# A change to a kernel

A Trainium2 kernel in raw Bass. Each change is traced through the code before it is run; then its result is given, and at the end why.

## The inputs

From the reference program:

~~~python
kernel_name = 'mk_seq_postln_d1_jaxref_r8_5ef821'
~~~

The reference program's inputs, by name, type and shape:

~~~text
L0_attn_x: float32 [4, 256, 256]
L0_attn_wq: float32 [256, 256]
L0_attn_wk: float32 [32, 256]
L0_attn_wv: float32 [32, 256]
L0_attn_wo: float32 [256, 256]
L0_attn_bq: float32 [256]
L0_attn_bk: float32 [32]
L0_attn_bv: float32 [32]
L0_ffn_router_w: float32 [8, 256]
L0_ffn_gate_up_proj: float32 [8, 256, 1024]
L0_ffn_down_proj: float32 [8, 512, 256]
L0_ffn_shared_gate_w: float32 [256, 512]
L0_ffn_shared_up_w: float32 [256, 512]
L0_ffn_shared_down_w: float32 [512, 256]
~~~

## The kernel

This version passes the check below. Parts that the changes do not touch are left out, as marked.

~~~python
import numpy as np
import concourse.bass as bass
from concourse import mybir
from contextlib import ExitStack
FP32 = mybir.dt.float32
FP32R = mybir.dt.float32r
BF16 = mybir.dt.bfloat16
U32 = mybir.dt.uint32
I32 = mybir.dt.int32
ALU = mybir.AluOpType
ACT = mybir.ActivationFunctionType
AX = mybir.AxisListType
P = 128
B, L, E = 4, 256, 256
T = B * L
NT = T // P
KE = E // P
HQ, HKV, D = 16, 2, 16
HALF = D // 2
HR = HQ + HKV
NQKV = (HQ + 2 * HKV) * D
NX, F = 8, 512
KF = F // P
TT = L // P
PAIRS = HQ // 2
NP = B * PAIRS
NG = NP // 2
GB = HQ // 4
CAP = 256
NSLOT = NX * CAP
THETA = 10000.0
EPS = 1e-5
MASKED = -1.0e30
WSET = KE * 2 * F + KF * E
NSETS = 1 + NX
SHARED_BLOCKS = T // CAP
NB = SHARED_BLOCKS + NX
RAW = 3
RING = 3
EARLY = 2
QUARTER = WSET // 4
def misc_uses():
    slots = [[] for _ in range(NP + 1)]
# ... lines 44 to 55 left out
            slots[at + 6] += [("wo", b - 1, 0)]
    first = [("proj", 0, 0), ("proj", 0, 1)] + [("qT", 0, i) for i in range(4)] + [("kT", 0, 0)]
    slots[NP] = [("otr", B - 1, 0), ("otr", B - 1, 1), ("onT", B - 1, 0), ("wo", B - 1, 0)]
    order = first + [u for s in slots for u in s]
    return first, slots, {u: i for i, u in enumerate(order)}
def set_of(block):
    return 0 if block < SHARED_BLOCKS else block - SHARED_BLOCKS + 1
def last_block(s):
    return SHARED_BLOCKS - 1 + s
def part_of(part):
    return slice(0, KE * 2 * F) if part == 0 else slice(KE * 2 * F, WSET)
def quarter(q, half=None):
    if half is None:
        return slice(q * QUARTER, (q + 1) * QUARTER)
    return slice(q * QUARTER + half * QUARTER // 2, q * QUARTER + (half + 1) * QUARTER // 2)
def split_steps():
    steps = {}
    for s in range(EARLY, NSETS):
        free = 0 if s < RING else last_block(s - RING) + 1
        for q in range(4):
            steps.setdefault(divmod(free * KF + 1 + q, KF), []).append((s, q))
    return steps
def raw_loaded(s):
    return 16 * sum(3 if r == 0 else 2 for r in range(s % RAW, s + 1, RAW))
def split_count(s, q):
    return 4 * (s - EARLY) + q + 1
def program(nc, x, xT, wqkvT, bqkv, woT, rwT, wgu, wd, swg, swu, swd, cosq, sinq, cf, cb, out):
    first_uses, slot_uses, use_at = misc_uses()
    split_at = split_steps()
    xs_dram = nc.dram_tensor("xs_dram", (NSLOT, E), FP32).ap()
    ys_dram = nc.dram_tensor("ys_dram", (NSLOT, E), FP32).ap()
    ctx = ExitStack()
    with ctx:
        def sb(name, shape, dt=FP32):
            return ctx.enter_context(nc.sbuf_tensor(name, shape, dt))
        def sem(name):
            return ctx.enter_context(nc.semaphore(name))
# ... lines 93 to 100 left out
        r1 = sb("r1", [P, NT, E])
        rw_s = sb("rw_s", [P, KE, NX])
        rw_r = sb("rw_r", [P, KE, 2, NX], FP32R)
        stats = sb("stats", [P, NT, 6])
        mv = sb("mv", [P, NT, 2])
# ... lines 106 to 113 left out
        score = sb("score", [P, NT])
# ... lines 115 to 128 left out
        def early(name, shape, dt=FP32):
            return attention.enter_context(nc.sbuf_tensor(name, shape, dt))
# ... lines 131 to 150 left out
        oT_s = early("oT_s", [P, GB, L])
        on = early("on", [P, TT, HQ, D])
        onT_s = early("onT_s", [P, TT, KE, P])
        attention.close()
        x1T_h = sb("x1T_h", [P, KE, T], FP32R)
        x1T_l = sb("x1T_l", [P, KE, T], FP32R)
        x1s = sb("x1s", [P, 2, E])
        w_h += [sb(f"w_h{i}", [P, WSET], FP32R) for i in range(EARLY, RING)]
        w_l += [sb(f"w_l{i}", [P, WSET], FP32R) for i in range(EARLY, RING)]
        xs = sb("xs", [P, 2, TT, E])
        ys = sb("ys", [P, 2, TT, E])
        xsT_h = sb("xsT_h", [P, 2, KE, CAP], FP32R)
        xsT_l = sb("xsT_l", [P, 2, KE, CAP], FP32R)
# ... lines 164 to 167 left out
        y_sh = sb("y_sh", [P, NT, E])
        back = sb("back", [P, NT, E])
        bank = [ctx.enter_context(nc.psum_tensor(f"bank{i}", [P, 512], FP32)) for i in range(8)]
        SCORES, PT, OT, MISC = [0, 2], [4, 5], 6, 7
# ... lines 172 to 176 left out
        raw_in = [sem(f"raw_in{i}") for i in range(RAW)]
# ... lines 178 to 190 left out
        x1T_full, x1T_high, x1T_low = sem("x1T_full"), sem("x1T_high"), sem("x1T_low")
        rw_ready = sem("rw_ready")
        logits_full, onehot_ready, rank_full = sem("logits_full"), sem("onehot_ready"), sem("rank_full")
        top_ready, score_ready, slot_ready = sem("top_ready"), sem("score_ready"), sem("slot_ready")
        scaled, zeroed = sem("scaled"), sem("zeroed")
        zero_rows = sem("zero_rows")
        scattered = [sem("scattered0"), sem("scattered1")]
        w_high, w_low_dve, w_low_pool = sem("w_high"), sem("w_low_dve"), sem("w_low_pool")
        early_high, early_low = sem("early_high"), sem("early_low")
        xs_in = [sem("xs_in0"), sem("xs_in1")]
        xsT_full, xsT_high, xsT_low = sem("xsT_full"), sem("xsT_high"), sem("xsT_low")
        gu_full, gate_ready, h_ready, h_high, h_low = (
            sem("gu_full"), sem("gate_ready"), sem("h_ready"), sem("h_high"), sem("h_low"))
        y_full, y_sh_ready, ys_ready = sem("y_full"), sem("y_sh_ready"), sem("ys_ready")
        ys_out = [sem("ys_out0"), sem("ys_out1")]
        got = [sem(f"got{t}") for t in range(NT)]
        var2, std2, done = sem("var2"), sem("std2"), sem("done")
        stored = sem("stored")
        over_ready, over_full, n_over_ready = sem("over_ready"), sem("over_full"), sem("n_over_ready")
        back_zero = sem("back_zero")
        o_w, o_rows, o_xT_full, o_xT, o_gu, o_gate, o_h, o_y, o_sum = (
            sem("o_weights"), sem("o_rows"), sem("o_xT_full"), sem("o_xT"), sem("o_gate_up"),
            sem("o_gate"), sem("o_h"), sem("o_y"), sem("o_sum"))
        block = ctx.enter_context(nc.Block())
        def gu(par, high, f, k, up):
            w = (w_h if high else w_l)[par][:, 0:KE * 2 * F].rearrange("p (k n) -> p k n", k=KE)
            return w[:, k, up * F + f * P:up * F + (f + 1) * P]
        def down(par, high, f):
            w = (w_h if high else w_l)[par][:, KE * 2 * F:].rearrange("p (f n) -> p f n", f=KF)
            return w[:, f, :]
        def overflow(eng):
            eng.wait_ge(n_over_ready, 1)
            return eng.If(eng.value_load(n_over[0:1, 0:1], min_val=0, max_val=T) > 0)
        @block.sync
        def _(sp):
# ... lines 226 to 229 left out
            sp.dma_start(wo_s[:, :, :], woT.rearrange("(k p) n -> p k n", p=P)).then_inc(ld_w, 16)
            sp.dma_start(r1[:, :, :], x.rearrange("(t p) e -> p t e", p=P)).then_inc(ld_r, 16)
            sp.dma_start(rw_s[:, :, :], rwT.rearrange("(k p) n -> p k n", p=P)).then_inc(ld_r, 16)
            sp.wait_ge(zeroed, 1)
# ... lines 234 to 237 left out
            def load_set(s):
                if s >= RAW:
                    if s - RAW < EARLY:
                        sp.wait_ge(early_low, 4 * (s - RAW) + 4)
                    else:
                        sp.wait_ge(w_low_dve, split_count(s - RAW, 3))
                        sp.wait_ge(w_low_pool, split_count(s - RAW, 3))
                r = w_raw[:, s % RAW, :]
                g, d = r[:, 0:KE * 2 * F].rearrange("p (k n) -> p k n", k=KE), r[:, KE * 2 * F:]
                if s == 0:
                    sp.dma_start(g[:, :, 0:F], swg.rearrange("(k p) n -> p k n", p=P)).then_inc(raw_in[0], 16)
                    sp.dma_start(g[:, :, F:], swu.rearrange("(k p) n -> p k n", p=P)).then_inc(raw_in[0], 16)
                    src = swd
                else:
                    sp.dma_start(g, wgu[s - 1].rearrange("(k p) n -> p k n", p=P)).then_inc(raw_in[s % RAW], 16)
                    src = wd[s - 1]
                sp.dma_start(d.rearrange("p (f n) -> p f n", f=KF),
                             src.rearrange("(f p) n -> p f n", p=P)).then_inc(raw_in[s % RAW], 16)
            for s in range(RAW):
                load_set(s)
            for s in range(RAW, 4):
                load_set(s)
            for n in range(SHARED_BLOCKS, NB):
                e = n - SHARED_BLOCKS
                if e == 0:
                    sp.wait_ge(scattered[0], 16 * (NT // 2))
                    sp.wait_ge(scattered[1], 16 * (NT // 2))
                if e >= 2:
                    sp.wait_ge(xsT_full, e - 1)
                sp.dma_start(xs[:, e % 2, :, :],
                             xs_dram[e * CAP:(e + 1) * CAP, :].rearrange("(t p) d -> p t d", p=P)
                             ).then_inc(xs_in[e % 2], 16)
                if e + 4 < NSETS:
                    load_set(e + 4)
                if e >= 1:
                    sp.wait_ge(ys_ready, e)
                    sp.dma_start(ys_dram[(e - 1) * CAP:e * CAP, :].rearrange("(t p) d -> p t d", p=P),
                                 ys[:, (e - 1) % 2, :, :]).then_inc(ys_out[(e - 1) % 2], 16)
            sp.wait_ge(ys_ready, NX)
            sp.dma_start(ys_dram[(NX - 1) * CAP:, :].rearrange("(t p) d -> p t d", p=P),
                         ys[:, (NX - 1) % 2, :, :]).then_inc(ys_out[(NX - 1) % 2], 16)
            with overflow(sp):
                with sp.Fori(0, NX) as e:
                    sp.wait_ge(o_sum, e * SHARED_BLOCKS + 1)
                    g, d = w_raw[:, 0, part_of(0)], w_raw[:, 0, part_of(1)]
                    sp.dma_start(g.rearrange("p (k n) -> p k n", k=KE),
                                 wgu[bass.ds(e, 1)].rearrange("a (k p) n -> p (a k) n", p=P)).then_inc(o_w, 16)
                    sp.dma_start(d.rearrange("p (f n) -> p f n", f=KF),
                                 wd[bass.ds(e, 1)].rearrange("a (f p) n -> p (a f) n", p=P)).then_inc(o_w, 16)
            for t in range(NT):
                sp.wait_ge(done, t + 1)
                sp.dma_start(out[t * P:(t + 1) * P, :], back[:, t, :]).then_inc(stored, 16)
            sp.wait_ge(stored, 16 * NT)
        @block.gpsimd
        def _(pool):
# ... lines 293 to 297 left out
            def split_early(s, q):
                c = quarter(q)
                pool.wait_ge(raw_in[s], raw_loaded(s))
                pool.tensor_scalar(w_h[s][:, c], w_raw[:, s, c], 1.0, None, ALU.mult).then_inc(early_high, 1)
                pool.wait_ge(early_high, 4 * s + q + 1)
                pool.tensor_tensor(w_l[s][:, c], w_raw[:, s, c], w_h[s][:, c].bitcast(FP32),
                                   ALU.subtract).then_inc(early_low, 1)
            early_quarters = [(s, q) for s in range(EARLY) for q in range(4)]
            for b in range(B):
                for t in range(TT):
# ... lines 308 to 312 left out
                    pool.tensor_tensor(rot_s[:, t, :, 0, :], qk[:, :, 1, :], sin_s[:, t, :, 0, :],
                                       ALU.mult).then_inc(rope_sin, 1)
                    pool.tensor_tensor(rot_s[:, t, :, 1, :], qk[:, :, 0, :], sin_s[:, t, :, 1, :],
                                       ALU.mult).then_inc(rope_sin, 1)
                    if b >= 2:
                        pool.wait_ge(pv_done, GB * (b - 1))
# ... lines 319 to 324 left out
            def split_low(s, q):
                pool.wait_ge(w_high, split_count(s, q))
                c = quarter(q, 1)
                pool.tensor_tensor(w_l[s % RING][:, c], w_raw[:, s % RAW, c],
                                   w_h[s % RING][:, c].bitcast(FP32), ALU.subtract).then_inc(w_low_pool, 1)
            pool.wait_ge(slot_ready, 1)
            pool.wait_ge(zero_rows, 16 * NX * TT)
            for t in range(NT):
                pool.wait_ge(scaled, t + 1)
                pool.indirect_dma_start(xs_dram, bass.IndirectOffsetOnAxis(ap=slot_u[:, t:t + 1], axis=0),
                                        x1s[:, t % 2, :], None, bounds_check=NSLOT - 1,
                                        oob_is_err=False).then_inc(scattered[t % 2], 16)
            pool.wait_ge(x1T_full, 1)
            pool.memset(back[:, :, :], 0.0).then_inc(back_zero, 1)
            for s in range(EARLY, NSETS):
                for q in range(4):
                    split_low(s, q)
            pool.wait_ge(back_zero, 1)
            pool.wait_ge(ys_out[0], 16 * (NX // 2))
            pool.wait_ge(ys_out[1], 16 * (NX // 2))
            for t in range(NT):
                pool.indirect_dma_start(back[:, t, :], None, ys_dram,
                                        bass.IndirectOffsetOnAxis(ap=slot_u[:, t:t + 1], axis=0),
                                        bounds_check=NSLOT - 1, oob_is_err=False).then_inc(got[t], 16)
        @block.scalar
        def _(act):
# ... lines 351 to 356 left out
            def high_parts(b, t):
                i = b * TT + t
                act.wait_ge(rope_sum, i + 1)
                if b:
                    act.wait_ge(misc_full, use_at[("kT", b - 1, 0)] + 1)
                act.activation(q4[:, t, :, 0:2, :], rot[:, t, 0:HQ, :].unsqueeze(2).broadcast_to((P, HQ, 2, D)),
                               ACT.Copy).then_inc(q_high, 1)
                act.activation(k4[:, t, :, :, 0, :], rot[:, t, HQ:, :].unsqueeze(2).broadcast_to((P, HKV, 4, D)),
                               ACT.Copy).then_inc(q_high, 1)
            def exps(p):
                b, u = divmod(p, PAIRS)
                act.wait_ge(max_ready, 2 * p + 2)
                if p >= 2:
                    act.wait_ge(pt_full, 2 * (p - 1))
                s = SCORES[p % 2]
                for j in range(2):
                    h = 2 * u + j
                    for t, src, dst in ((1, bank[s][:, j * L:(j + 1) * L], probs[:, p % 2, j, 0:L]),
                                        (0, bank[s + 1][:, j * P:(j + 1) * P], probs[:, p % 2, j, L:L + P])):
                        act.activation(dst, src, ACT.Exp, bias=negmax[:, b, t, h:h + 1],
                                       accum_out=denom[:, b, t, h:h + 1]).then_inc(exp_ready, 1)
# ... lines 378 to 401 left out
            def o_evac(g):
                act.wait_ge(pv_done, g + 1)
                if g >= GB:
                    act.wait_ge(misc_full, use_at[("otr", g // GB - 1, 1)] + 1)
                act.activation(oT_s[:, g % GB, :], bank[OT][:, 0:L], ACT.Copy).then_inc(o_ev, 1)
# ... lines 407 to 429 left out
            def split_high(s, q):
                act.wait_ge(raw_in[s % RAW], raw_loaded(s))
                if s >= RING:
                    act.wait_ge(y_full, last_block(s - RING) + 1)
                c = quarter(q)
                act.activation(w_h[s % RING][:, c], w_raw[:, s % RAW, c], ACT.Copy).then_inc(w_high, 1)
            act.wait_ge(var_ready, 1)
            act.activation(std[:, :], mv[:, :, 1], ACT.Sqrt).then_inc(std_ready, 1)
            for c in range(NT // 2):
                act.wait_ge(x1T_full, c + 1)
# ... lines 440 to 442 left out
            act.wait_ge(top_ready, 1)
            act.activation(score[:, :], top[:, :], ACT.Sigmoid).then_inc(score_ready, 1)
            def silu(n, f):
                i = n * KF + f
                act.wait_ge(gu_full, i + 1)
                if i >= 2:
                    act.wait_ge(h_ready, i - 1)
                act.activation(gate[:, i % 2, :], bank[4 + i % 4][:, 0:CAP], ACT.Silu).then_inc(gate_ready, 1)
            def h_split(n, f):
                i = n * KF + f
                act.wait_ge(h_ready, i + 1)
                if n >= 2:
                    act.wait_ge(y_full, n - 1)
                act.activation(hT_h[:, n % 2, f, :], hT[:, i % 2, :], ACT.Copy).then_inc(h_high, 1)
            def xs_high(e):
                act.wait_ge(xsT_full, e + 1)
                if e >= 2:
                    act.wait_ge(gu_full, (SHARED_BLOCKS + e - 1) * KF)
                act.activation(xsT_h[:, e % 2, :, :], bank[2 + e % 2][:, :].rearrange("p (k q) -> p k q", k=KE),
                               ACT.Copy).then_inc(xsT_high, 1)
            def ys_copy(e):
                n = SHARED_BLOCKS + e
                act.wait_ge(y_full, n + 1)
                if e >= 2:
                    act.wait_ge(ys_out[e % 2], 16 * (e // 2))
                act.activation(ys[:, e % 2, :, :].rearrange("p t d -> p (t d)"), bank[n % 2][:, :],
                               ACT.Copy).then_inc(ys_ready, 1)
            for n in range(NB):
                for f in range(KF):
                    silu(n, f)
                    if f:
                        h_split(n, f - 1)
                    if f == 1 and n > SHARED_BLOCKS:
                        e = n - 1 - SHARED_BLOCKS
                        ys_copy(e)
                    if f == 3 and n + 1 >= SHARED_BLOCKS and n + 1 < NB:
                        xs_high(n + 1 - SHARED_BLOCKS)
                    for s, q in split_at.get((n, f), []):
                        split_high(s, q)
                h_split(n, KF - 1)
            ys_copy(NX - 1)
            with overflow(act):
                with act.Fori(0, NX * SHARED_BLOCKS) as i:
                    for f in range(KF):
                        act.wait_ge(o_gu, i * KF + f + 1)
                        act.wait_ge(o_h, i * KF + f + 1)
                        act.activation(gate[:, 0, :], bank[4][:, 0:CAP], ACT.Silu).then_inc(o_gate, 1)
            act.wait_ge(var2, 1)
            act.activation(std[:, :], mv[:, :, 1], ACT.Sqrt).then_inc(std2, 1)
        @block.vector
        def _(dve):
            links = [0]
            def link(ins):
                links[0] += 1
                ins.then_inc(dve_link, 1)
                dve.wait_ge(dve_link, links[0])
            def low_parts(b, t):
                i = b * TT + t
                dve.wait_ge(q_high, 2 * i + 2)
                dve.tensor_tensor(q4[:, t, :, 2:4, :], rot[:, t, 0:HQ, :].unsqueeze(2).broadcast_to((P, HQ, 2, D)),
                                  q4[:, t, :, 0:2, :].bitcast(FP32), ALU.subtract).then_inc(q_low, 1)
                dve.tensor_tensor(k4[:, t, :, :, 1, :], rot[:, t, HQ:, :].unsqueeze(2).broadcast_to((P, HKV, 4, D)),
                                  k4[:, t, :, :, 0, :].bitcast(FP32), ALU.subtract).then_inc(q_low, 1)
# ... lines 506 to 558 left out
            def maxes(p):
                b, u = divmod(p, PAIRS)
                dve.wait_ge(scores_full, p + 1)
                s = SCORES[p % 2]
                dve.reduce_max(negmax[:, b, 1, 2 * u:2 * u + 2], bank[s][:, :].rearrange("p (h k) -> p h k", h=2),
                               AX.X, negate=True).then_inc(max_ready, 1)
                dve.reduce_max(negmax[:, b, 0, 2 * u:2 * u + 2],
                               bank[s + 1][:, 0:2 * P].rearrange("p (h k) -> p h k", h=2),
                               AX.X, negate=True).then_inc(max_ready, 1)
# ... lines 568 to 604 left out
            def split_low(s, q):
                dve.wait_ge(w_high, split_count(s, q))
                c = quarter(q, 0)
                dve.tensor_tensor(w_l[s % RING][:, c], w_raw[:, s % RAW, c],
                                  w_h[s % RING][:, c].bitcast(FP32), ALU.subtract).then_inc(w_low_dve, 1)
# ... lines 610 to 635 left out
            link(dve.reduce_sum(over[:, :], place[:, :, :], AX.X))
            link(dve.tensor_tensor(over[:, :], slot_f[:, :], over[:, :], ALU.is_ge))
            dve.tensor_copy(over_b[:, :], over[:, :]).then_inc(over_ready, 1)
            link(dve.scalar_tensor_tensor(out=slot_f[:, :], in0=over[:, :], scalar=float(NSLOT),
                                          in1=slot_f[:, :], op0=ALU.mult, op1=ALU.add))
            dve.tensor_copy(slot_u[:, :], slot_f[:, :]).then_inc(slot_ready, 1)
            dve.tensor_tensor(over_mask[:, :, :], onehot[:, :, :],
                              over[:, :].unsqueeze(2).broadcast_to((P, NT, NX)), ALU.mult)
            dve.wait_ge(over_full, 1)
            link(dve.reduce_sum(n_over_f[:, :], bank[3][:, NT * NX:NT * NX + NT], AX.X))
            dve.tensor_copy(n_over[:, :], n_over_f[:, :]).then_inc(n_over_ready, 1)
            dve.wait_ge(score_ready, 1)
            def scale_rows(t):
                if t >= 2:
                    dve.wait_ge(scattered[t % 2], 16 * (t // 2))
                dve.tensor_scalar(x1s[:, t % 2, :], r1[:, t, :], score[:, t:t + 1], None,
                                  ALU.mult).then_inc(scaled, 1)
            def h_product(n, f):
                i = n * KF + f
                dve.wait_ge(gate_ready, i + 1)
                if i >= 2:
                    dve.wait_ge(h_high, i - 1)
                    dve.wait_ge(h_low, i - 1)
                dve.tensor_tensor(hT[:, i % 2, :], bank[4 + i % 4][:, CAP:2 * CAP], gate[:, i % 2, :],
                                  ALU.mult).then_inc(h_ready, 1)
            def h_rest(n, f):
                i = n * KF + f
                dve.wait_ge(h_high, i + 1)
                dve.tensor_tensor(hT_l[:, n % 2, f, :], hT[:, i % 2, :], hT_h[:, n % 2, f, :].bitcast(FP32),
                                  ALU.subtract).then_inc(h_low, 1)
            def xs_low(e):
                dve.wait_ge(xsT_high, e + 1)
                dve.tensor_tensor(xsT_l[:, e % 2, :, :], bank[2 + e % 2][:, :].rearrange("p (k q) -> p k q", k=KE),
                                  xsT_h[:, e % 2, :, :].bitcast(FP32), ALU.subtract).then_inc(xsT_low, 1)
            rows = 0
            for n in range(NB):
                for f in range(KF):
                    h_product(n, f)
                    if f:
                        h_rest(n, f - 1)
                    if f == 1 and 1 <= n <= SHARED_BLOCKS:
                        dve.wait_ge(y_full, n)
                        dve.tensor_tensor(y_sh[:, (n - 1) * TT:n * TT, :],
                                          bank[(n - 1) % 2][:, :].rearrange("p (t e) -> p t e", t=TT),
                                          r1[:, (n - 1) * TT:n * TT, :], ALU.add).then_inc(y_sh_ready, 1)
                    if f == 3 and n + 1 >= SHARED_BLOCKS and n + 1 < NB:
                        xs_low(n + 1 - SHARED_BLOCKS)
                    if rows < NT:
                        scale_rows(rows)
                        rows += 1
                    for s, q in split_at.get((n, f), []):
                        split_low(s, q)
                h_rest(n, KF - 1)
            with overflow(dve):
                dve.sem_inc(o_h, 1)
                dve.sem_inc(o_sum, 1)
                with dve.Fori(0, NX) as e:
                    with dve.Fori(0, SHARED_BLOCKS) as c:
                        i = e * SHARED_BLOCKS + c
                        for t in range(TT):
                            dve.tensor_scalar(xs[:, 0, t, :],
                                              r1[:, bass.ds(c * TT + t, 1), :].rearrange("p a e -> p (a e)"),
                                              score[:, bass.ds(c * TT + t, 1)], None, ALU.mult
                                              ).then_inc(o_rows, 1)
                        dve.wait_ge(o_xT_full, i + 1)
                        dve.tensor_copy(xsT_o, bank[2][:, :].rearrange("p (k c) -> p k c", k=KE)
                                        ).then_inc(o_xT, 1)
                        for f in range(KF):
                            dve.wait_ge(o_gate, i * KF + f + 1)
                            dve.tensor_tensor(hT_o[:, f, :], bank[4][:, CAP:2 * CAP], gate[:, 0, :],
                                              ALU.mult).then_inc(o_h, 1)
                        dve.wait_ge(o_y, i + 1)
                        for t in range(TT):
                            rows = y_sh[:, bass.ds(c * TT + t, 1), :].rearrange("p a e -> p (a e)")
                            last = dve.scalar_tensor_tensor(
                                out=rows, in0=bank[0][:, t * E:(t + 1) * E],
                                scalar=over_mask[:, bass.ds(c * TT + t, 1), bass.ds(e, 1)].rearrange("p a b -> p (a b)"),
                                in1=rows, op0=ALU.mult, op1=ALU.add)
                        last.then_inc(o_sum, 1)
                        dve.wait_ge(o_sum, i + 2)
            for t in range(NT):
                dve.wait_ge(got[t], 16)
                link(dve.tensor_tensor(y_sh[:, t, :], y_sh[:, t, :], back[:, t, :], ALU.add))
                link(dve.bn_stats(stats[:, t, :], y_sh[:, t, :]))
                link(dve.bn_aggr(mv[:, t, :], stats[:, t, :]))
            dve.tensor_scalar(mv[:, :, 1], mv[:, :, 1], EPS, None, ALU.add).then_inc(var2, 1)
            dve.wait_ge(std2, 1)
            link(dve.reciprocal(rstd[:, :], std[:, :]))
            for t in range(NT):
                dve.tensor_scalar(back[:, t, :], y_sh[:, t, :], mv[:, t, 0:1], rstd[:, t:t + 1],
                                  ALU.subtract, ALU.mult).then_inc(done, 1)
        @block.tensor
        def _(pe):
            def scores(p):
# ... lines 730 to 744 left out
                pe.matmul(bank[s + 1][:, 0:2 * P].rearrange("p (h k) -> p h k", h=2), ident_b, mask2,
                          start=False, stop=True).then_inc(scores_full, 1)
            def transpose_probs(p, j):
                pe.wait_ge(exp_ready, 4 * p + 2 * j + 2)
                if p:
                    pe.wait_ge(pt_ev[j], p)
                pr = probs[:, p % 2, j, :]
                for dst, src in ((0, L), (P, 0), (2 * P, P)):
                    last = pe.transpose(bank[PT[j]][:, dst:dst + P], pr[:, src:src + P], ident)
                last.then_inc(pt_full, 1)
# ... lines 755 to 848 left out
                              start=(k == 0), stop=False)
                for k in range(KE):
                    last = pe.matmul(o[:, 0:NX], x1T_l[:, k, t * P:(t + 1) * P], rw_r[:, k, 0, :],
                                     start=False, stop=(k == KE - 1))
            last.then_inc(logits_full, 1)
            def products(n):
                if n < SHARED_BLOCKS:
                    c = slice(n * CAP, (n + 1) * CAP)
                    return [(x1T_h[:, k, c], x1T_l[:, k, c]) for k in range(KE)]
                e = n - SHARED_BLOCKS
                return [(xsT_h[:, e % 2, k, :], xsT_l[:, e % 2, k, :]) for k in range(KE)]
            def weights(s, q):
                if s < EARLY:
                    pe.wait_ge(early_low, 4 * s + q + 1)
                else:
                    pe.wait_ge(w_low_dve, split_count(s, q))
                    pe.wait_ge(w_low_pool, split_count(s, q))
            def gate_up(n, f):
                i = n * KF + f
                par = set_of(n) % RING
                if f == 0:
                    weights(set_of(n), 2)
                    if n >= SHARED_BLOCKS:
                        pe.wait_ge(xsT_low, n - SHARED_BLOCKS + 1)
                if i >= 4:
                    pe.wait_ge(h_ready, i - 3)
                xt = products(n)
                for up in range(2):
                    o = bank[4 + i % 4][:, up * CAP:(up + 1) * CAP]
                    for k in range(KE):
                        pe.matmul(o, gu(par, True, f, k, up), xt[k][0], start=(k == 0), stop=False)
                        pe.matmul(o, gu(par, True, f, k, up), xt[k][1], start=False, stop=False)
                        last = pe.matmul(o, gu(par, False, f, k, up), xt[k][0], start=False, stop=(k == KE - 1))
                last.then_inc(gu_full, 1)
            def down_rows(n):
                par = set_of(n) % RING
                pe.wait_ge(h_low, (n + 1) * KF)
                weights(set_of(n), 3)
                if n >= 2:
                    if n - 2 < SHARED_BLOCKS:
                        pe.wait_ge(y_sh_ready, n - 1)
                    else:
                        pe.wait_ge(ys_ready, n - 1 - SHARED_BLOCKS)
                for t in range(TT):
                    o = bank[n % 2][:, t * E:(t + 1) * E]
                    c = slice(t * P, (t + 1) * P)
                    for f in range(KF):
                        pe.matmul(o, hT_h[:, n % 2, f, c], down(par, True, f), start=(f == 0), stop=False)
                        pe.matmul(o, hT_h[:, n % 2, f, c], down(par, False, f), start=False, stop=False)
                        last = pe.matmul(o, hT_l[:, n % 2, f, c], down(par, True, f), start=False,
                                         stop=(f == KF - 1))
                last.then_inc(y_full, 1)
            def rows_T(e):
                pe.wait_ge(xs_in[e % 2], 16 * (e // 2 + 1))
                if e >= 2:
                    pe.wait_ge(xsT_low, e - 1)
                for k in range(KE):
                    for t in range(TT):
                        last = pe.transpose(bank[2 + e % 2][:, k * CAP + t * P:k * CAP + (t + 1) * P],
                                            xs[:, e % 2, t, k * P:(k + 1) * P], ident)
                last.then_inc(xsT_full, 1)
            for n in range(NB):
                for f in range(KF):
# ... lines 912 to 920 left out
                    if n == 0 and f == 1:
                        pe.wait_ge(over_ready, 1)
                        pe.matmul(bank[3][:, NT * NX:NT * NX + NT], ones_b, over_b[:, :], start=True,
                                  stop=True).then_inc(over_full, 1)
                    if f == 0 and n:
                        down_rows(n - 1)
                    if f == 2 and n + 1 >= SHARED_BLOCKS and n + 1 < NB:
                        rows_T(n + 1 - SHARED_BLOCKS)
            down_rows(NB - 1)
            with overflow(pe):
                with pe.Fori(0, NX) as e, pe.Fori(0, SHARED_BLOCKS) as c:
                    i = e * SHARED_BLOCKS + c
                    pe.wait_ge(o_rows, i * TT + TT)
                    for k in range(KE):
                        for t in range(TT):
                            last = pe.transpose(bank[2][:, k * CAP + t * P:k * CAP + (t + 1) * P],
                                                xs[:, 0, t, k * P:(k + 1) * P], ident)
                    last.then_inc(o_xT_full, 1)
                    pe.wait_ge(o_xT, i + 1)
                    pe.wait_ge(o_w, e * 32 + 32)
                    g, d = w_raw[:, 0, part_of(0)], w_raw[:, 0, part_of(1)]
                    g, d = g.rearrange("p (k n) -> p k n", k=KE), d.rearrange("p (f n) -> p f n", f=KF)
                    for f in range(KF):
                        pe.wait_ge(o_h, i * KF + f + 1)
                        for up in range(2):
                            for k in range(KE):
                                n = up * F + f * P
                                last = pe.matmul(bank[4][:, up * CAP:(up + 1) * CAP], g[:, k, n:n + P],
                                                 xsT_o[:, k, :], start=(k == 0), stop=(k == KE - 1))
                        last.then_inc(o_gu, 1)
                    pe.wait_ge(o_h, i * KF + KF + 1)
                    for t in range(TT):
                        for f in range(KF):
                            last = pe.matmul(bank[0][:, t * E:(t + 1) * E], hT_o[:, f, t * P:(t + 1) * P],
                                             d[:, f, :], start=(f == 0), stop=(f == KF - 1))
                    last.then_inc(o_y, 1)
def constants():
    half = np.arange(HALF, dtype=np.float32) / np.float32(HALF)
# ... lines 959 to 965 left out
    cf = np.concatenate([eye, np.tile(np.arange(NX, dtype=np.float32), (P, 1))], 1)
# ... lines 967 to 971 left out
def kernel(**inputs):
# ... lines 973 to 993 left out
    args = [nc.dram_tensor(n, v.shape, mybir.dt.from_np(v.dtype), kind="ExternalInput").ap()
            for n, v in arrays.items()]
    out = nc.dram_tensor("out", (T, E), FP32, kind="ExternalOutput").ap()
# ... lines 997 to 1000 left out
~~~

## The check

Each version is built for the chip and then run in the instruction-level simulator with its race detector on. The run must end, and the outputs must be finite and agree with the reference within bounds. A version can fail by a data race, a semaphore race, a deadlock, NaN or inf, wrong values, a read of memory that it has not written, or a refusal by the build. The simulator fills memory that was never written with NaN and refuses most reads of bytes that still belong to an earlier tile.

## Change 1, to the kernel above

~~~diff
--- before.py
+++ after.py
@@ -32,9 +32,11 @@
 EPS = 1e-5
 MASKED = -1.0e30
 WSET = KE * 2 * F + KF * E
-NSETS = 1 + NX
-SHARED_BLOCKS = T // CAP
-NB = SHARED_BLOCKS + NX
+NSETS = NX + 2
+CHUNKS = T // CAP
+SH1 = CHUNKS // 2
+NB = CHUNKS + NX
+SH2 = SH1 + NX
 RAW = 3
 RING = 3
 EARLY = 2
@@ -59,9 +61,11 @@
     order = first + [u for s in slots for u in s]
     return first, slots, {u: i for i, u in enumerate(order)}
 def set_of(block):
-    return 0 if block < SHARED_BLOCKS else block - SHARED_BLOCKS + 1
+    return min(max(block - SH1 + 1, 0), NSETS - 1)
+def chunk_of(block):
+    return block if block < SH1 else block - NX if block >= SH2 else None
 def last_block(s):
-    return SHARED_BLOCKS - 1 + s
+    return SH1 - 1 + s
 def part_of(part):
     return slice(0, KE * 2 * F) if part == 0 else slice(KE * 2 * F, WSET)
 def quarter(q, half=None):
@@ -76,7 +80,7 @@
             steps.setdefault(divmod(free * KF + 1 + q, KF), []).append((s, q))
     return steps
 def raw_loaded(s):
-    return 16 * sum(3 if r == 0 else 2 for r in range(s % RAW, s + 1, RAW))
+    return 16 * sum(3 if r in (0, NSETS - 1) else 2 for r in range(s % RAW, s + 1, RAW))
 def split_count(s, q):
     return 4 * (s - EARLY) + q + 1
 def program(nc, x, xT, wqkvT, bqkv, woT, rwT, wgu, wd, swg, swu, swd, cosq, sinq, cf, cb, out):
@@ -154,7 +158,7 @@
         attention.close()
         x1T_h = sb("x1T_h", [P, KE, T], FP32R)
         x1T_l = sb("x1T_l", [P, KE, T], FP32R)
-        x1s = sb("x1s", [P, 2, E])
+        x1s = sb("x1s", [P, NT, E])
         w_h += [sb(f"w_h{i}", [P, WSET], FP32R) for i in range(EARLY, RING)]
         w_l += [sb(f"w_l{i}", [P, WSET], FP32R) for i in range(EARLY, RING)]
         xs = sb("xs", [P, 2, TT, E])
@@ -194,7 +198,7 @@
         top_ready, score_ready, slot_ready = sem("top_ready"), sem("score_ready"), sem("slot_ready")
         scaled, zeroed = sem("scaled"), sem("zeroed")
         zero_rows = sem("zero_rows")
-        scattered = [sem("scattered0"), sem("scattered1")]
+        scattered = sem("scattered")
         w_high, w_low_dve, w_low_pool = sem("w_high"), sem("w_low_dve"), sem("w_low_pool")
         early_high, early_low = sem("early_high"), sem("early_low")
         xs_in = [sem("xs_in0"), sem("xs_in1")]
@@ -208,9 +212,9 @@
         stored = sem("stored")
         over_ready, over_full, n_over_ready = sem("over_ready"), sem("over_full"), sem("n_over_ready")
         back_zero = sem("back_zero")
-        o_w, o_rows, o_xT_full, o_xT, o_gu, o_gate, o_h, o_y, o_sum = (
+        o_w, o_rows, o_xT_full, o_xT, o_gu, o_gate, o_h, o_y, o_sum, o_link = (
             sem("o_weights"), sem("o_rows"), sem("o_xT_full"), sem("o_xT"), sem("o_gate_up"),
-            sem("o_gate"), sem("o_h"), sem("o_y"), sem("o_sum"))
+            sem("o_gate"), sem("o_h"), sem("o_y"), sem("o_sum"), sem("o_link"))
         block = ctx.enter_context(nc.Block())
         def gu(par, high, f, k, up):
             w = (w_h if high else w_l)[par][:, 0:KE * 2 * F].rearrange("p (k n) -> p k n", k=KE)
@@ -244,9 +248,9 @@
                         sp.wait_ge(w_low_pool, split_count(s - RAW, 3))
                 r = w_raw[:, s % RAW, :]
                 g, d = r[:, 0:KE * 2 * F].rearrange("p (k n) -> p k n", k=KE), r[:, KE * 2 * F:]
-                if s == 0:
-                    sp.dma_start(g[:, :, 0:F], swg.rearrange("(k p) n -> p k n", p=P)).then_inc(raw_in[0], 16)
-                    sp.dma_start(g[:, :, F:], swu.rearrange("(k p) n -> p k n", p=P)).then_inc(raw_in[0], 16)
+                if s in (0, NSETS - 1):
+                    sp.dma_start(g[:, :, 0:F], swg.rearrange("(k p) n -> p k n", p=P)).then_inc(raw_in[s % RAW], 16)
+                    sp.dma_start(g[:, :, F:], swu.rearrange("(k p) n -> p k n", p=P)).then_inc(raw_in[s % RAW], 16)
                     src = swd
                 else:
                     sp.dma_start(g, wgu[s - 1].rearrange("(k p) n -> p k n", p=P)).then_inc(raw_in[s % RAW], 16)
@@ -257,11 +261,12 @@
                 load_set(s)
             for s in range(RAW, 4):
                 load_set(s)
-            for n in range(SHARED_BLOCKS, NB):
-                e = n - SHARED_BLOCKS
-                if e == 0:
-                    sp.wait_ge(scattered[0], 16 * (NT // 2))
-                    sp.wait_ge(scattered[1], 16 * (NT // 2))
+            def store_rows(e):
+                sp.wait_ge(ys_ready, e + 1)
+                sp.dma_start(ys_dram[e * CAP:(e + 1) * CAP, :].rearrange("(t p) d -> p t d", p=P),
+                             ys[:, e % 2, :, :]).then_inc(ys_out[e % 2], 16)
+            sp.wait_ge(scattered, 16 * NT)
+            for e in range(NX):
                 if e >= 2:
                     sp.wait_ge(xsT_full, e - 1)
                 sp.dma_start(xs[:, e % 2, :, :],
@@ -269,16 +274,13 @@
                              ).then_inc(xs_in[e % 2], 16)
                 if e + 4 < NSETS:
                     load_set(e + 4)
-                if e >= 1:
-                    sp.wait_ge(ys_ready, e)
-                    sp.dma_start(ys_dram[(e - 1) * CAP:e * CAP, :].rearrange("(t p) d -> p t d", p=P),
-                                 ys[:, (e - 1) % 2, :, :]).then_inc(ys_out[(e - 1) % 2], 16)
-            sp.wait_ge(ys_ready, NX)
-            sp.dma_start(ys_dram[(NX - 1) * CAP:, :].rearrange("(t p) d -> p t d", p=P),
-                         ys[:, (NX - 1) % 2, :, :]).then_inc(ys_out[(NX - 1) % 2], 16)
+                if e >= 2:
+                    store_rows(e - 2)
+            store_rows(NX - 2)
+            store_rows(NX - 1)
             with overflow(sp):
                 with sp.Fori(0, NX) as e:
-                    sp.wait_ge(o_sum, e * SHARED_BLOCKS + 1)
+                    sp.wait_ge(o_sum, e * CHUNKS + 1)
                     g, d = w_raw[:, 0, part_of(0)], w_raw[:, 0, part_of(1)]
                     sp.dma_start(g.rearrange("p (k n) -> p k n", k=KE),
                                  wgu[bass.ds(e, 1)].rearrange("a (k p) n -> p (a k) n", p=P)).then_inc(o_w, 16)
@@ -332,8 +334,8 @@
             for t in range(NT):
                 pool.wait_ge(scaled, t + 1)
                 pool.indirect_dma_start(xs_dram, bass.IndirectOffsetOnAxis(ap=slot_u[:, t:t + 1], axis=0),
-                                        x1s[:, t % 2, :], None, bounds_check=NSLOT - 1,
-                                        oob_is_err=False).then_inc(scattered[t % 2], 16)
+                                        x1s[:, t, :], None, bounds_check=NSLOT - 1,
+                                        oob_is_err=False).then_inc(scattered, 16)
             pool.wait_ge(x1T_full, 1)
             pool.memset(back[:, :, :], 0.0).then_inc(back_zero, 1)
             for s in range(EARLY, NSETS):
@@ -457,11 +459,11 @@
             def xs_high(e):
                 act.wait_ge(xsT_full, e + 1)
                 if e >= 2:
-                    act.wait_ge(gu_full, (SHARED_BLOCKS + e - 1) * KF)
+                    act.wait_ge(gu_full, (SH1 + e - 1) * KF)
                 act.activation(xsT_h[:, e % 2, :, :], bank[2 + e % 2][:, :].rearrange("p (k q) -> p k q", k=KE),
                                ACT.Copy).then_inc(xsT_high, 1)
             def ys_copy(e):
-                n = SHARED_BLOCKS + e
+                n = SH1 + e
                 act.wait_ge(y_full, n + 1)
                 if e >= 2:
                     act.wait_ge(ys_out[e % 2], 16 * (e // 2))
@@ -469,20 +471,18 @@
                                ACT.Copy).then_inc(ys_ready, 1)
             for n in range(NB):
                 for f in range(KF):
+                    if f == 2 and SH1 <= n + 1 < SH2:
+                        xs_high(n + 1 - SH1)
                     silu(n, f)
                     if f:
                         h_split(n, f - 1)
-                    if f == 1 and n > SHARED_BLOCKS:
-                        e = n - 1 - SHARED_BLOCKS
-                        ys_copy(e)
-                    if f == 3 and n + 1 >= SHARED_BLOCKS and n + 1 < NB:
-                        xs_high(n + 1 - SHARED_BLOCKS)
+                    if f == 1 and SH1 <= n - 1 < SH2:
+                        ys_copy(n - 1 - SH1)
                     for s, q in split_at.get((n, f), []):
                         split_high(s, q)
                 h_split(n, KF - 1)
-            ys_copy(NX - 1)
             with overflow(act):
-                with act.Fori(0, NX * SHARED_BLOCKS) as i:
+                with act.Fori(0, NX * CHUNKS) as i:
                     for f in range(KF):
                         act.wait_ge(o_gu, i * KF + f + 1)
                         act.wait_ge(o_h, i * KF + f + 1)
@@ -639,17 +639,14 @@
             link(dve.scalar_tensor_tensor(out=slot_f[:, :], in0=over[:, :], scalar=float(NSLOT),
                                           in1=slot_f[:, :], op0=ALU.mult, op1=ALU.add))
             dve.tensor_copy(slot_u[:, :], slot_f[:, :]).then_inc(slot_ready, 1)
+            dve.wait_ge(score_ready, 1)
+            for t in range(NT):
+                dve.tensor_scalar(x1s[:, t, :], r1[:, t, :], score[:, t:t + 1], None, ALU.mult).then_inc(scaled, 1)
             dve.tensor_tensor(over_mask[:, :, :], onehot[:, :, :],
                               over[:, :].unsqueeze(2).broadcast_to((P, NT, NX)), ALU.mult)
             dve.wait_ge(over_full, 1)
             link(dve.reduce_sum(n_over_f[:, :], bank[3][:, NT * NX:NT * NX + NT], AX.X))
             dve.tensor_copy(n_over[:, :], n_over_f[:, :]).then_inc(n_over_ready, 1)
-            dve.wait_ge(score_ready, 1)
-            def scale_rows(t):
-                if t >= 2:
-                    dve.wait_ge(scattered[t % 2], 16 * (t // 2))
-                dve.tensor_scalar(x1s[:, t % 2, :], r1[:, t, :], score[:, t:t + 1], None,
-                                  ALU.mult).then_inc(scaled, 1)
             def h_product(n, f):
                 i = n * KF + f
                 dve.wait_ge(gate_ready, i + 1)
@@ -667,31 +664,55 @@
                 dve.wait_ge(xsT_high, e + 1)
                 dve.tensor_tensor(xsT_l[:, e % 2, :, :], bank[2 + e % 2][:, :].rearrange("p (k q) -> p k q", k=KE),
                                   xsT_h[:, e % 2, :, :].bitcast(FP32), ALU.subtract).then_inc(xsT_low, 1)
-            rows = 0
+            def chunk(a, c):
+                return a[:, c * TT:(c + 1) * TT, :]
+            def add_shared(n):
+                c = chunk_of(n)
+                dve.wait_ge(y_full, n + 1)
+                dve.tensor_tensor(chunk(y_sh, c), bank[n % 2][:, :].rearrange("p (t e) -> p t e", t=TT),
+                                  chunk(y_sh if n == NB - 1 else r1, c), ALU.add).then_inc(y_sh_ready, 1)
+            def add_routed(c):
+                for t in range(c * TT, (c + 1) * TT):
+                    dve.wait_ge(got[t], 16)
+                    last = dve.tensor_tensor(y_sh[:, t, :], (r1 if c == CHUNKS - 1 else y_sh)[:, t, :],
+                                             back[:, t, :], ALU.add)
+                return last
+            def moments(c, link=link):
+                for t in range(c * TT, (c + 1) * TT):
+                    last = dve.bn_stats(stats[:, t, :], y_sh[:, t, :])
+                link(last)
+                for t in range(c * TT, (c + 1) * TT):
+                    last = dve.bn_aggr(mv[:, t, :], stats[:, t, :])
+                return last
             for n in range(NB):
                 for f in range(KF):
+                    if f == 2 and SH1 <= n + 1 < SH2:
+                        xs_low(n + 1 - SH1)
                     h_product(n, f)
                     if f:
                         h_rest(n, f - 1)
-                    if f == 1 and 1 <= n <= SHARED_BLOCKS:
-                        dve.wait_ge(y_full, n)
-                        dve.tensor_tensor(y_sh[:, (n - 1) * TT:n * TT, :],
-                                          bank[(n - 1) % 2][:, :].rearrange("p (t e) -> p t e", t=TT),
-                                          r1[:, (n - 1) * TT:n * TT, :], ALU.add).then_inc(y_sh_ready, 1)
-                    if f == 3 and n + 1 >= SHARED_BLOCKS and n + 1 < NB:
-                        xs_low(n + 1 - SHARED_BLOCKS)
-                    if rows < NT:
-                        scale_rows(rows)
-                        rows += 1
+                    if f == 1 and n and chunk_of(n - 1) is not None:
+                        add_shared(n - 1)
                     for s, q in split_at.get((n, f), []):
                         split_low(s, q)
                 h_rest(n, KF - 1)
+            for c in range(CHUNKS):
+                if c == CHUNKS - 1:
+                    link(add_routed(c))
+                    add_shared(NB - 1)
+                    dve.wait_ge(y_sh_ready, CHUNKS)
+                else:
+                    if c == CHUNKS - 2:
+                        dve.wait_ge(y_sh_ready, CHUNKS - 1)
+                    link(add_routed(c))
+                last = moments(c)
+            link(last)
             with overflow(dve):
                 dve.sem_inc(o_h, 1)
                 dve.sem_inc(o_sum, 1)
                 with dve.Fori(0, NX) as e:
-                    with dve.Fori(0, SHARED_BLOCKS) as c:
-                        i = e * SHARED_BLOCKS + c
+                    with dve.Fori(0, CHUNKS) as c:
+                        i = e * CHUNKS + c
                         for t in range(TT):
                             dve.tensor_scalar(xs[:, 0, t, :],
                                               r1[:, bass.ds(c * TT + t, 1), :].rearrange("p a e -> p (a e)"),
@@ -713,11 +734,14 @@
                                 in1=rows, op0=ALU.mult, op1=ALU.add)
                         last.then_inc(o_sum, 1)
                         dve.wait_ge(o_sum, i + 2)
-            for t in range(NT):
-                dve.wait_ge(got[t], 16)
-                link(dve.tensor_tensor(y_sh[:, t, :], y_sh[:, t, :], back[:, t, :], ALU.add))
-                link(dve.bn_stats(stats[:, t, :], y_sh[:, t, :]))
-                link(dve.bn_aggr(mv[:, t, :], stats[:, t, :]))
+                over_links = [0]
+                def over_link(ins):
+                    over_links[0] += 1
+                    ins.then_inc(o_link, 1)
+                    dve.wait_ge(o_link, over_links[0])
+                for c in range(CHUNKS):
+                    last = moments(c, over_link)
+                over_link(last)
             dve.tensor_scalar(mv[:, :, 1], mv[:, :, 1], EPS, None, ALU.add).then_inc(var2, 1)
             dve.wait_ge(std2, 1)
             link(dve.reciprocal(rstd[:, :], std[:, :]))
@@ -852,10 +876,10 @@
                                      start=False, stop=(k == KE - 1))
             last.then_inc(logits_full, 1)
             def products(n):
-                if n < SHARED_BLOCKS:
-                    c = slice(n * CAP, (n + 1) * CAP)
+                if chunk_of(n) is not None:
+                    c = slice(chunk_of(n) * CAP, (chunk_of(n) + 1) * CAP)
                     return [(x1T_h[:, k, c], x1T_l[:, k, c]) for k in range(KE)]
-                e = n - SHARED_BLOCKS
+                e = n - SH1
                 return [(xsT_h[:, e % 2, k, :], xsT_l[:, e % 2, k, :]) for k in range(KE)]
             def weights(s, q):
                 if s < EARLY:
@@ -868,8 +892,8 @@
                 par = set_of(n) % RING
                 if f == 0:
                     weights(set_of(n), 2)
-                    if n >= SHARED_BLOCKS:
-                        pe.wait_ge(xsT_low, n - SHARED_BLOCKS + 1)
+                    if chunk_of(n) is None:
+                        pe.wait_ge(xsT_low, n - SH1 + 1)
                 if i >= 4:
                     pe.wait_ge(h_ready, i - 3)
                 xt = products(n)
@@ -885,10 +909,10 @@
                 pe.wait_ge(h_low, (n + 1) * KF)
                 weights(set_of(n), 3)
                 if n >= 2:
-                    if n - 2 < SHARED_BLOCKS:
-                        pe.wait_ge(y_sh_ready, n - 1)
+                    if chunk_of(n - 2) is None:
+                        pe.wait_ge(ys_ready, n - 1 - SH1)
                     else:
-                        pe.wait_ge(ys_ready, n - 1 - SHARED_BLOCKS)
+                        pe.wait_ge(y_sh_ready, chunk_of(n - 2) + 1)
                 for t in range(TT):
                     o = bank[n % 2][:, t * E:(t + 1) * E]
                     c = slice(t * P, (t + 1) * P)
@@ -924,12 +948,12 @@
                                   stop=True).then_inc(over_full, 1)
                     if f == 0 and n:
                         down_rows(n - 1)
-                    if f == 2 and n + 1 >= SHARED_BLOCKS and n + 1 < NB:
-                        rows_T(n + 1 - SHARED_BLOCKS)
+                    if f == 1 and SH1 <= n + 1 < SH2:
+                        rows_T(n + 1 - SH1)
             down_rows(NB - 1)
             with overflow(pe):
-                with pe.Fori(0, NX) as e, pe.Fori(0, SHARED_BLOCKS) as c:
-                    i = e * SHARED_BLOCKS + c
+                with pe.Fori(0, NX) as e, pe.Fori(0, CHUNKS) as c:
+                    i = e * CHUNKS + c
                     pe.wait_ge(o_rows, i * TT + TT)
                     for k in range(KE):
                         for t in range(TT):
~~~

### Trace

1. Hunks in order.
- Constants: NSETS=10, CHUNKS=4, SH1=2, NB=12, SH2=10. `set_of`, `chunk_of` and `last_block` are redrawn.
- `raw_loaded` counts 3 DMAs for sets 0 and 9.
- `x1s` grows from 2 to NT=8 rows of E. `scattered` becomes one semaphore, and `o_link` is new.
- SP: `load_set` treats set 9 as shared; `store_rows(e-2)` replaces the store of e-1; the scatter wait is 16*NT.
- Pool: scatters read `x1s[:, t, :]`.
- ACT: `xs_high` moves to f==2 ahead of `silu`; `ys_copy` runs at n-1 in 2..9.
- DVE: scaling moves before the blocks; `add_shared`, `add_routed` and `moments` are new; the closing statistics are regrouped and repeated in the overflow branch.
- PE: `products`, the waits of `gate_up` and `down_rows`, and `rows_T` at f==1.

2. Block to set. `min(max(block - SH1 + 1, 0), NSETS - 1)` gives blocks 0,1 → 0; 2 → 1; 9 → 8; 10 → 9; 11 → 9. `chunk_of` gives 0,1 → 0,1; 2..9 → None; 10,11 → 2,3. `last_block(s)`=s+1 is the true last block for s=0..8, and it is called only with s-RING ≤ 6. Every chunk and expert appears once.

3. Weight sets. raw_in[0] receives sets 0,3,6,9. `raw_loaded(9)` = 16*(3+2+2+3) = 160, and `load_set(9)` issues three DMAs on `raw_in[s % RAW]` = raw_in[0]. It is called at e=5, after `split_count(6, 3)` = 20 on both low semaphores, so slot 0 has no reader on Pool or DVE. ACT's read precedes theirs through w_high. Splits of set 9 start at divmod(8*4+1,4) = (8,1) and end at (9,0); `gate_up(10,0)` waits for `split_count(9, 2)` = 31. The target w_h[0] held set 6, last used in block 7, and ACT waits y_full ≥ `last_block(6)+1` = 8. PE issues down_rows(7) at (8,0), ahead of need.

4. Can SP block itself?
- e=2: xs load waits xsT_full 1 (rows_T(0) at block 1); load_set(6) waits split (3,3), done at (3,0); store_rows(0) waits ys_copy(0) at (3,1).
- e=3's xs load follows, wanted by rows_T(3) at (4,1).
- e=5: load_set(9) needs (6,0); store_rows(3) needs ys_copy(3) at (6,1). e=6's xs load follows and is wanted at (7,1).
- e=7: store_rows(5) needs (8,1); then store_rows(6) and store_rows(7) need (9,1) and (10,1). ys_copy(7) waits ys_out[1] ≥ 48, stores 1, 3 and 5, all issued earlier.
Each wait lands before its consumer, so no cycle appears.

5. Startup. rows_T(0) now runs at n=1, f==1. Its chain is xs_in ← SP `wait_ge(scattered, 16 * NT)` ← Pool `scaled` and `slot_ready` ← DVE before the blocks. Scaling precedes `dve.wait_ge(over_full, 1)`, and needs only score_ready, which ACT gives from top_ready. Nothing in that chain waits for block 1. Could `scattered` be met by a wrong mix of increments? The Trainium skill's DMA page warns that two in-flight DMAs on one semaphore can fill an intermediate count; here the only wait is the full total 128, which needs all eight.

6. Banks 2 and 3. rows_T(0) writes bank 2 after slot_ready, so DVE's reads of bank 2 are over. rows_T(1) writes bank 3 at block 2; DVE's read of `bank[3][:, NT * NX:...]` precedes its h_products, and PE passed `h_ready, i - 3` for i≥4 by then. For e≥2 PE waits xsT_low e-1. ACT at (n,2), with n=e+1, waits xsT_full e+1, which PE gives at (n,1), and gu_full 4n-th count, already met. DVE at (n,2) waits xsT_high. h_product(n,2) wants h_high through (n,0), which ACT gives at (n,1). The lines fixing PE's gate_up placement (912 to 920) are left out; with issue up to two steps ahead gate_up(n,3) wants h_ready 4n, still satisfied.

7. xsT reuse. xs_high(e) waits `gu_full, (SH1 + e - 1) * KF`: for e=2, 12, thus blocks 0..2 done, block 2 being expert 0. For e=7, 32, blocks 0..7, expert 5 in block 7. Correct.

8. Banks 0 and 1 in down_rows. n=2: y_sh_ready ≥1; n=3: ≥2; n=4: ys_ready ≥1; n=10: ys_ready ≥7; n=11: ys_ready ≥8. Consumers: add_shared(0) at (1,1), add_shared(1) at (2,1), ys_copy(e) at (e+3,1), add_shared(10) at (11,1), add_shared(11) after the loop. All twelve banks' contents are drained once.

9. DVE read-after-write on y_sh. add_routed(0) and (1) read y_sh without a direct wait on y_sh_ready. The Trainium skill's VectorE page says the DRAIN does not make same-engine read-after-write safe, so is there an edge? add_shared(10) does `dve.wait_ge(y_full, n + 1)` = 11. PE's down_rows(2) and (3) waited y_sh_ready 1 and 2 before contributing to that count, so chunks 0 and 1 are ordered by way of PE. For c=2, `dve.wait_ge(y_sh_ready, CHUNKS - 1)` = 3 covers add_shared(10). For c=3, `link(add_routed(c))` precedes add_shared(11), then the wait for 4 precedes moments.

10. Residual arithmetic. Chunks 0,1,2: y_sh = bank + r1, then + back. Chunk 3: y_sh = r1 + back, then bank + y_sh, since n == NB-1. One residual each.

11. Links over two instructions. add_routed and moments attach one increment to the second of two. The skill's PSUM page calls the VectorE queue strict FIFO and says engine-attached updates fire on completion. The later op's increment therefore comes after the earlier op's writes. moments links the last bn_stats before bn_aggr, and the last aggregate is linked before mv is changed.

12. Gathers. Pool finishes split_low through set 9, waits `ys_out` 64 on each, and back_zero. DVE's got waits come after the blocks, and no `ys_dram` store waits on them.

13. Overflow branch. Counts use CHUNKS consistently: SP `e * CHUNKS + 1`, ACT NX*CHUNKS=32 trips, PE the same pair of loops. SP overwrites w_raw slot 0, now set 9; DVE's seed of o_sum follows its wait for y_full 12, behind PE's wait for all splits. `over_link` counts on its own o_link, so skipping the branch leaves `links` intact; five increments match five waits.

14. x1s. DVE writes each of the eight rows before its own scatter, which waits for `scaled` t+1, with no reuse. Growth is 6 KiB per partition. Visible late tensors: nine 12 KiB weight buffers 108, x1T 16, r1, y_sh, back and x1s 32, xs, ys and xsT 16. Several allocations are left out, so the total cannot be formed; space stays the open risk. The area reuses attention memory, but x1s is written after routing, hence after attention finished. The semaphore count is unchanged: one scattered removed, o_link added.

15. Weighing. No printed line leads to a cycle, unordered access or wrong sum. The riskiest new access is add_routed's read of y_sh for chunks 0 and 1, closed by the y_full wait of 11 inside add_shared(10). The remaining doubt is unseen SBUF space. The forecast is a pass.

Verdict before the run: it passes the check (chance of passing: 80 in 100).

### Result

The version passed the check.

## Why change 1 passed

A near version deadlocked:

~~~text
DeadlockException: Deadlock detected!
simulate(): machine quiescent with 13 timeline(s) still parked — deadlock:
  The program has branches, so an instruction said to be still to come may never run.
  Core 0: DVE is stuck at I-2342 (TensorScalarPtr, kernel.py:744): dve_link (Sem131) is 47 and must be >= 52. DVE I-2316 (BNStats, kernel.py:682) would have added 1, but DVE has gone past it and it hasn't run.
  Core 0: PE is stuck at I-4453 (EventSemaphore): barrier_Pool_Activation_PE_DVE_SP_release (Sem97) is 0 and must be >= 1. PL I-4460 (EventSemaphore) would add 4, but comes 1 instruction after I-4459, where PL is stuck.
  Core 0: SP is stuck a
~~~

From that version to this one:

~~~diff
--- before.py
+++ after.py
@@ -213,7 +213,7 @@
         over_ready, over_full, n_over_ready = sem("over_ready"), sem("over_full"), sem("n_over_ready")
         back_zero = sem("back_zero")
-        o_w, o_rows, o_xT_full, o_xT, o_gu, o_gate, o_h, o_y, o_sum = (
+        o_w, o_rows, o_xT_full, o_xT, o_gu, o_gate, o_h, o_y, o_sum, o_link = (
             sem("o_weights"), sem("o_rows"), sem("o_xT_full"), sem("o_xT"), sem("o_gate_up"),
-            sem("o_gate"), sem("o_h"), sem("o_y"), sem("o_sum"))
+            sem("o_gate"), sem("o_h"), sem("o_y"), sem("o_sum"), sem("o_link"))
         block = ctx.enter_context(nc.Block())
         def gu(par, high, f, k, up):
@@ -678,5 +678,5 @@
                                              back[:, t, :], ALU.add)
                 return last
-            def moments(c):
+            def moments(c, link=link):
                 for t in range(c * TT, (c + 1) * TT):
                     last = dve.bn_stats(stats[:, t, :], y_sh[:, t, :])
@@ -735,7 +735,12 @@
                         last.then_inc(o_sum, 1)
                         dve.wait_ge(o_sum, i + 2)
+                over_links = [0]
+                def over_link(ins):
+                    over_links[0] += 1
+                    ins.then_inc(o_link, 1)
+                    dve.wait_ge(o_link, over_links[0])
                 for c in range(CHUNKS):
-                    last = moments(c)
-                link(last)
+                    last = moments(c, over_link)
+                over_link(last)
             dve.tensor_scalar(mv[:, :, 1], mv[:, :, 1], EPS, None, ALU.add).then_inc(var2, 1)
             dve.wait_ge(std2, 1)
~~~

The easiest place to break was the recomputation of the moments inside `overflow(dve)`. `link` raises its Python counter `links[0]` while the program is being built, but `dve_link` rises only when the instruction executes. A skipped branch therefore leaves every later `link` wait too high. This rule follows from the code and is confirmed by the message.

In the near version the branch contributes four links through `moments(c)` and one through `link(last)`, five in all. The message shows exactly that gap: `dve_link` "is 47 and must be >= 52". It names BNStats I-2316 as an increment that "DVE has gone past" without running. The parked TensorScalarPtr I-2342 is likely the first closing `dve.tensor_scalar`, held by the wait that follows the `reciprocal` link. PE's barrier wait is probably downstream of that one: it waits for PL, and the message is cut off before it says why PL is stuck.

The passing version gives the branch its own count: `last = moments(c, over_link)` and `over_link(last)` use `o_link`, with each increment and its wait both inside the branch. Skipping it then drops five increments together with their five waits, and `links` advances only on code that always runs. If the branch runs, the counts match 1 to 5.

The trace in hindsight. Step 13 decided it: `over_link` counts on `o_link`, so "skipping the branch leaves `links` intact", and its five increments equal 52 − 47. Step 15 ranked `add_routed` as riskier, though the near run failed at the link. Step 6 rested in part on the left-out placement of `gate_up`, and step 14 could not form the SBUF total; the pass settles both for the checker. Step 11's claim that the last op's increment covers the earlier op's writes is an inference. The VectorE page says the DRAIN is not a data-visibility fence, and the chip side is not run.

To carry over. When a helper that counts semaphore links at build time is called inside a runtime branch, check whether a skipped branch leaves later waits outside it expecting increments that never ran. Waiting on increments inside the branch only there, or in another engine's branch on the same condition, as `o_rows` and `o_sum` are here, avoids this.
